# A change to a kernel

A Trainium2 kernel in Tile for eight cores. Each change is traced through the code before it is run; then its result is given, and at the end why.

## The inputs

From the reference program:

~~~python
kernel_name = 'mk_prb_d1_jaxref_r4_a3a1dd'
~~~

The reference program's inputs, by name, type and shape, before any split over the cores:

~~~text
L0_attn_x: bfloat16 [2, 2048, 256]
L0_attn_Wqk_t: bfloat16 [256, 256]
L0_attn_Wv_t: bfloat16 [256, 256]
L0_attn_Wo_t: bfloat16 [256, 256]
L0_attn_tau_t: bfloat16 [16, 1, 1]
L0_attn_Wqk_c: bfloat16 [256, 256]
L0_attn_Wv_c: bfloat16 [256, 256]
L0_attn_Wo_c: bfloat16 [256, 256]
L0_attn_tau_c: bfloat16 [8, 1, 1]
L0_attn_ln1_w: bfloat16 [256]
L0_attn_ln1_b: bfloat16 [256]
L0_attn_ln2_w: bfloat16 [256]
L0_attn_ln2_b: bfloat16 [256]
L0_attn_gamma1: bfloat16 [256]
L0_attn_gamma2: bfloat16 [256]
L0_ffn_router_W: bfloat16 [256, 8]
L0_ffn_router_b: bfloat16 [8]
L0_ffn_W1: bfloat16 [8, 256, 1024]
L0_ffn_b1: bfloat16 [8, 1024]
L0_ffn_W2: bfloat16 [8, 1024, 256]
L0_ffn_b2: bfloat16 [8, 256]
~~~

## The kernel

This version passes the check below. Lines that stand in the diff are not repeated here, as marked.

~~~python
import concourse.bass as bass
import concourse.tile as tile
from concourse import mybir
from concourse.masks import make_identity
dt = mybir.dt
BF, F32 = dt.bfloat16, dt.float32
A = mybir.AluOpType
AF = mybir.ActivationFunctionType
AX = mybir.AxisListType
EPS = 1e-5
ALL = [list(range(8))]
def input_shard_spec():
    head4 = ("core_b", "hbm")
    return {
        "L0_attn_Wqk_t": (None, head4),
        "L0_attn_Wv_t": (None, head4),
        "L0_attn_tau_t": (head4, None, None),
    }
def kernel(tc, ins, outs):
    nc = tc.nc
    V, S, G, PE, SY = nc.vector, nc.scalar, nc.gpsimd, nc.tensor, nc.sync
    out = outs[0]
    x = ins["L0_attn_x"]
    from contextlib import ExitStack
    es = ExitStack()
# ... lines 26 to 41 stand in the diff
        xt = [ct([128, 4, 256], BF, f"xt{P}") for P in range(4)]
        xv = x.rearrange("b (q c2 P t) d -> b P c2 t q d", q=4, c2=2, P=4, t=64)
        for P in range(4):
            for c2 in range(2):
                SY.dma_start(out=xt[P][64 * c2:64 * c2 + 64], in_=xv[bass.ds(bsel, 1), P, c2][0])
        xo = ct([128, 4, 256], BF, "xo")
        xv2 = x.rearrange("b (c P t) d -> b c t P d", c=8, P=4, t=64)
        for b in range(2):
            SY.dma_start(out=xo[64 * b:64 * b + 64], in_=xv2[b, bass.ds(pid, 1)][0])
        wq = ct([128, 2, 64], BF, "wq")
        S.dma_start(out=wq[:], in_=ins["L0_attn_Wqk_t"].rearrange("(k p) c -> p k c", p=128))
        wv = ct([128, 2, 64], BF, "wv")
        S.dma_start(out=wv[:], in_=ins["L0_attn_Wv_t"].rearrange("(k p) c -> p k c", p=128))
        vec8 = ct([8, 128], BF, "vec8")
        for i, n in enumerate(("ln1_w", "ln1_b", "ln2_w", "ln2_b")):
            S.dma_start(out=vec8[2 * i:2 * i + 2], in_=ins["L0_attn_" + n].rearrange("(k p) -> k p", p=128))
        tau4 = ct([128, 4], BF, "tau4")
        S.dma_start(out=tau4[:], in_=ins["L0_attn_tau_t"].rearrange("h a b -> (a b) h").broadcast_to([128, 4]))
        wo = ct([128, 4, 256], BF, "wo")
        G.memset(wo[:], 0.0)
        wov = ins["L0_attn_Wo_t"].rearrange("(R h d) c -> h d R c", h=4, d=16)
        for h in range(4):
            G.dma_start(out=wo[32 * h:32 * h + 16], in_=wov[h])
        gam1 = ct([128, 256], BF, "gam1")
        G.dma_start(out=gam1[:], in_=ins["L0_attn_gamma1"].rearrange("(o c) -> o c", o=1).broadcast_to([128, 256]))
        gam2 = ct([128, 256], BF, "gam2")
        G.dma_start(out=gam2[:], in_=ins["L0_attn_gamma2"].rearrange("(o c) -> o c", o=1).broadcast_to([128, 256]))
        wqc = ct([128, 2, 256], BF, "wqc")
        G.dma_start(out=wqc[:], in_=ins["L0_attn_Wqk_c"].rearrange("(k p) c -> p k c", p=128))
        wvc = ct([128, 2, 256], BF, "wvc")
        G.dma_start(out=wvc[:], in_=ins["L0_attn_Wv_c"].rearrange("(k p) c -> p k c", p=128))
        woc = ct([128, 2, 256], BF, "woc")
        G.dma_start(out=woc[:], in_=ins["L0_attn_Wo_c"].rearrange("(k p) c -> p k c", p=128))
        tauc = ct([128, 2], BF, "tauc")
        tcv = ins["L0_attn_tau_c"].rearrange("(v k) a b -> k (a b) v", k=4)
        for k in range(4):
            G.dma_start(out=tauc[32 * k:32 * k + 32], in_=tcv[k].broadcast_to([32, 2]), allow_slow_non_contiguous=True)
        rw = ct([128, 2, 8], BF, "rw")
        G.dma_start(out=rw[:], in_=ins["L0_ffn_router_W"].rearrange("(k p) c -> p k c", p=128))
        rb = ct([128, 8], BF, "rb")
        G.dma_start(out=rb[:], in_=ins["L0_ffn_router_b"].rearrange("(o c) -> o c", o=1).broadcast_to([128, 8]))
        b1r = ct([64, 128], BF, "b1r")
        G.dma_start(out=b1r[:], in_=ins["L0_ffn_b1"].rearrange("e (f p) -> (e f) p", p=128))
        b2 = ct([8, 256], BF, "b2")
        G.dma_start(out=b2[:], in_=ins["L0_ffn_b2"][:, :])
        idf = ct([128, 128], F32, "idf")
        make_identity(nc, idf[:])
        idb = ct([128, 128], BF, "idb")
        V.tensor_copy(idb[:], idf[:])
        zero1 = ct([128, 1], F32, "zero1")
        V.memset(zero1[:], 0.0)
        def rsq(out_ap, in_ap):
            t = wk.tile([128, 4], F32, name="rsqt")
            n = in_ap.shape[1]
            S.activation(t[:, 0:n], in_ap, AF.Ln)
            S.activation(out_ap, t[:, 0:n], AF.Exp, scale=-0.5)
        pv = miscb()
        PE.transpose(pv[:, 0:8], vec8[:], idb[0:8, 0:8])
        lnv = ct([128, 8], F32, "lnv")
        V.tensor_copy(lnv[:], pv[:, 0:8])
        def lnc(i, k):
            return lnv[:, 2 * i + k:2 * i + k + 1]
        stau = ct([128, 4], F32, "stau")
        V.tensor_scalar(stau[:], tau4[:], 1e-18, 0.5, op0=A.max, op1=A.mult)
        S.activation(stau[:], stau[:], AF.Ln)
        S.activation(stau[:], stau[:], AF.Exp, scale=0.5)
        wp = ct([128, 2, 128], BF, "wp")
        for k in range(2):
            V.scalar_tensor_tensor(
                wp[:, k, 0:64].rearrange("p (h d) -> p h d", d=16),
                wq[:, k, :].rearrange("p (h d) -> p h d", d=16), lnc(0, k),
                stau[:].unsqueeze(2).broadcast_to([128, 4, 16]), op0=A.mult, op1=A.mult)
            V.tensor_scalar(wp[:, k, 64:128], wv[:, k, :], lnc(0, k), None, op0=A.mult)
        lb1 = ct([128, 2, 128], BF, "lb1")
        lb2 = ct([128, 2, 128], BF, "lb2")
        for k in range(2):
            V.tensor_copy(lb1[:, k, :], lnc(1, k).broadcast_to([128, 128]))
            V.tensor_copy(lb2[:, k, :], lnc(3, k).broadcast_to([128, 128]))
        pb = misc()
        for k in range(2):
            PE.matmul(pb[:, 0:64], lhsT=lb1[:, k, :], rhs=wv[:, k, :], start=(k == 0), stop=(k == 1))
        vb = ct([128, 64], F32, "vb")
        V.tensor_copy(vb[:], pb[:, 0:64])
        LT, RT, VA = [], [], []
        for P in range(4):
            LT.append(ct([128, 512], BF, f"LT{P}"))
            RT.append(ct([128, 512], BF, f"RT{P}"))
            VA.append(ct([128, 4, 4, 32], BF, f"VA{P}"))
            G.memset(VA[P][:, :, :, 16:32], 1.0)
        Lx = [ct([128, 4, 4, 32], BF, f"Lx{i}") for i in range(2)]
        Rx = [ct([128, 4, 4, 32], BF, f"Rx{i}") for i in range(2)]
        for i in range(2):
            G.memset(Lx[i][:, :, :, 16:32], 0.0)
            G.memset(Rx[i][:, :, :, 16:32], 0.0)
            G.memset(Lx[i][:, :, :, 19:22], 1.0)
            G.memset(Rx[i][:, :, :, 16:19], 1.0)
        def prep(P):
            st = wk.tile([128, 4, 6], F32, name="st")
            mv = wk.tile([128, 4, 2], F32, name="mv")
            for q in range(4):
                V.bn_stats(st[:, q, :], xt[P][:, q, :])
# ... lines 143 to 173 stand in the diff
            V.tensor_scalar(Lv[:, :, 16], q2[:], -0.5, None, op0=A.mult)
            r1 = wk.tile([128, 16], F32, name="r1")
# ... lines 176 to 183 stand in the diff
            for q in range(4):
# ... lines 185 to 278 stand in the diff
        q0 = ct([128, 256], BF, "q0")
# ... lines 280 to 314 stand in the diff
                    PE.matmul(px[64 * b:64 * b + 64, 0:256], lhsT=rc[:, 4 * b + r, :], rhs=wo[:, r, :],
# ... lines 316 to 336 stand in the diff
            qf = wk.tile([128, 256], BF, name="qf")
# ... lines 338 to 350 stand in the diff
                    for k in range(4):
                        c0 = m * 128 + 32 * k
                        o0 = b * 64 + m * 32
# ... lines 354 to 381 stand in the diff
            cc.remote_dma_broadcast_einops(gr[:], gacc[:], remote_sem=sem, repeat="R p f -> S p R f")
            cc.wait_inc(sem, 16, acquire=[gr[:]])
        Gm = ct([128, 128], F32, "Gm")
        V.tensor_reduce(Gm[:], gr[:].rearrange("p r f -> p f r"), axis=AX.X, op=A.add)
        i32 = ct([128, 32], F32, "i32")
        V.tensor_copy(i32[0:32, :], idf[0:32, 0:32])
        for k in range(1, 4):
            V.tensor_copy(i32[32 * k:32 * k + 32, :], idf[32 * k:32 * k + 32, 32 * k:32 * k + 32])
        ones = ct([128, 128], F32, "ones")
        V.memset(ones[:], 0.0)
        for k in range(4):
            V.memset(ones[32 * k:32 * k + 32, 32 * k:32 * k + 32], 1.0)
        Gd = ct([128, 4, 32], F32, "Gd")
        G3 = Gm[:].rearrange("p (g d) -> p g d", d=32)
        V.tensor_tensor(Gd[:], G3, i32[:].unsqueeze(1).broadcast_to([128, 4, 32]), op=A.mult)
        pqd = misc()
        PE.matmul(pqd[:, 0:128], lhsT=ones[:], rhs=Gd[:].rearrange("p g d -> p (g d)"), start=True, stop=True)
        q2c = ct([128, 4], F32, "q2c")
        V.tensor_reduce(q2c[:], Gd[:], axis=AX.X, op=A.add)
        u = ct([128, 4, 32], F32, "u")
        V.scalar_tensor_tensor(u[:].rearrange("p g d -> p (g d)"), Gm[:], 2.0, pqd[:, 0:128], op0=A.mult, op1=A.subtract)
        V.tensor_tensor(u[:], u[:], q2c[:].unsqueeze(2).broadcast_to([128, 4, 32]), op=A.subtract)
        tcs = ct([128, 2], F32, "tcs")
        V.tensor_scalar(tcs[:], tauc[:], 2048.0 ** -0.5, None, op0=A.mult)
        for b in range(2):
            for m in range(2):
                V.tensor_scalar(u[:, 2 * b + m, :], u[:, 2 * b + m, :], tcs[:, m:m + 1], None, op0=A.mult)
        um = ct([128, 4], F32, "um")
        V.tensor_reduce(um[:], u[:], axis=AX.X, op=A.max)
        V.tensor_tensor(u[:], u[:], um[:].unsqueeze(2).broadcast_to([128, 4, 32]), op=A.subtract)
        S.activation(u[:], u[:], AF.Exp)
        us = ct([128, 4], F32, "us")
        V.tensor_reduce(us[:], u[:], axis=AX.X, op=A.add)
        ur = ct([128, 4], F32, "ur")
        V.reciprocal(ur[:], us[:])
        bd = ct([128, 4, 128], BF, "bd")
        V.memset(bd[:], 0.0)
        for k in range(4):
            sl = slice(32 * k, 32 * k + 32)
            V.tensor_tensor(bd[sl, :, sl], u[sl], ur[sl].unsqueeze(2).broadcast_to([32, 4, 32]), op=A.mult)
        T = ct([128, 4, 256], BF, "T")
        for b in range(2):
            pT = misc()
            for m in range(2):
                PE.matmul(pT[:, m * 256:m * 256 + 256], lhsT=bd[:, 2 * b + m, :], rhs=woc[:, m, :], start=True, stop=True)
            V.tensor_copy(T[:, 2 * b:2 * b + 2, :].rearrange("p m c -> p (m c)"), pT[:])
        fin = ct([128, 4, 256], BF, "fin")
        for P in range(4):
            pf = misc()
            for m in range(2):
                for b in range(2):
                    c0 = P * 128 + 64 * b
                    PE.matmul(pf[64 * b:64 * b + 64, 0:256], lhsT=vT[:, m, c0:c0 + 64], rhs=T[:, 2 * b + m, :],
                              start=(m == 0), stop=(m == 1), tile_position=(0, 64 * b))
            V.tensor_tensor(fin[:, P, :], pf[:, 0:256], base[:, P, :], op=A.add)
        fr = ct([128, 8, 1024], BF, "fr")
        with tc.collective(replica_groups=ALL, shared_outs=[fr[:]], sems=1) as cc:
            (sem,) = cc.sems
            cc.remote_dma_broadcast_einops(fr[:], fin[:].rearrange("p a c -> p (a c)"), remote_sem=sem, repeat="R p f -> S p R f")
            cc.wait_inc(sem, 16, acquire=[fr[:]])
        ov = out.rearrange("b (c P t) d -> b t c P d", c=8, P=4, t=64)
        for b in range(2):
            SY.dma_start(out=ov[b], in_=fr[64 * b:64 * b + 64].rearrange("p c (P d) -> p c P d", P=4))
~~~

## The check

Each version is built for the chip and then run in the instruction-level simulator with its race detector on. The run must end, and the outputs must be finite and agree with the reference within bounds. A version can fail by a data race, a semaphore race, a deadlock, NaN or inf, wrong values, a read of memory that it has not written, or a refusal by the build. The simulator fills memory that was never written with NaN and refuses most reads of bytes that still belong to an earlier tile. Tile gives a tile its slot at its first write; tiles of one tag take their slots in the order in which the code first writes them, while other ready work may be reordered; a deadlock over slots is found when the kernel is built. The race detector takes semaphore waits and drains, with what follows from them, as order. Queue order serves between TensorE's matmuls and transposes, except in the row-tile case below; on another engine it does not order a compute instruction's write after an earlier compute instruction's read, whatever the distance. It also counts as data races, when nothing orders them, two engines on one PSUM bank and 32-partition quadrant, reads included; two matmuls from different row tiles of one tiling mode into one bank and quadrant; and two Pool instructions in which different Q7 cores both read or both write the same 16 partitions, the cores being counted from each operand's start partition. A wait on an engine's compute instruction covers its earlier compute instructions. Most reads of SBUF or PSUM bytes last written under another tensor's name are refused, padding included.

## Change 1, to the kernel above

~~~diff
--- before.py
+++ after.py
@@ -26,16 +26,24 @@
     with es:
         cst = es.enter_context(tc.sbuf_pool(name="cst", bufs=1))
         wk = es.enter_context(tc.sbuf_pool(name="wk", bufs=2))
-        ep = es.enter_context(tc.sbuf_pool(name="ep", bufs=3))
-        sp_ = es.enter_context(tc.psum_pool(name="sps", bufs=2))
+        ep = es.enter_context(tc.sbuf_pool(name="ep", bufs=7))
+        wpl = es.enter_context(tc.sbuf_pool(name="wpl", bufs=6))
+        dr = es.enter_context(tc.tile_pool(name="dram", bufs=1, space=bass.MemoryType.DRAM))
+        sp_ = es.enter_context(tc.psum_pool(name="sps", bufs=3))
         op_ = es.enter_context(tc.psum_pool(name="ops", bufs=1))
-        mp_ = es.enter_context(tc.psum_pool(name="mps", bufs=3))
+        mp_ = es.enter_context(tc.psum_pool(name="mps", bufs=1))
         def ct(shape, dtype, name):
             return cst.tile(shape, dtype, name=name)
+        wide = [True]
         def misc():
-            return mp_.tile([128, 512], F32, name="misc", tag="misc")
+            if wide[0]:
+                return sp_.tile([128, 1024], F32, name="sm", tag="s")[:, 0:512]
+            return mp_.tile([128, 512], F32, name="misc", tag="misc")[:]
         def miscb():
-            return mp_.tile([128, 1024], BF, name="miscb", tag="misc")
+            if wide[0]:
+                return sp_.tile([128, 2048], BF, name="smb", tag="s")[:, 0:1024]
+            return mp_.tile([128, 1024], BF, name="miscb", tag="misc")[:]
+        es.enter_context(tc.manual_schedule(engines={mybir.EngineType.PE, mybir.EngineType.Activation}))
         S.preload_act_table_set("natural_log_exp_and_others")
         pid = SY.partition_id()
         bsel = pid // 4
@@ -143,31 +151,37 @@
                 V.bn_aggr(mv[:, q, :], st[:, q, :])
             sc = wk.tile([128, 4], F32, name="sc")
             V.tensor_scalar(sc[:], mv[:, :, 1], 1.0 + EPS, EPS * EPS + EPS, op0=A.mult, op1=A.add)
+            yield 1
             rsq(sc[:], sc[:])
             nm = wk.tile([128, 4], F32, name="nm")
             V.scalar_tensor_tensor(nm[:], mv[:, :, 0], -1.0, sc[:], op0=A.mult, op1=A.mult)
             z = wk.tile([128, 4, 256], BF, name="z")
             for q in range(4):
-                G.tensor_scalar(z[:, q, :], xt[P][:, q, :], sc[:, q:q + 1], nm[:, q:q + 1], op0=A.mult, op1=A.add)
+                (V if q % 2 else G).tensor_scalar(z[:, q, :], xt[P][:, q, :], sc[:, q:q + 1], nm[:, q:q + 1],
+                                                  op0=A.mult, op1=A.add)
+            yield 1
             pz = miscb()
             for q in range(4):
                 for k in range(2):
                     PE.transpose(pz[:, k * 512 + q * 128:k * 512 + q * 128 + 128], z[:, q, k * 128:k * 128 + 128], idb[:])
             zT = wk.tile([128, 2, 512], BF, name="zT")
-            V.tensor_copy(zT[:].rearrange("p k t -> p (k t)"), pz[:])
+            V.tensor_copy(zT[:].rearrange("p k t -> p (k t)"), pz)
+            yield 1
             pr = misc()
             for q in range(4):
                 for k in range(2):
                     PE.matmul(pr[:, q * 128:q * 128 + 128], lhsT=zT[:, k, q * 128:q * 128 + 128], rhs=wp[:, k, :],
                               start=(k == 0), stop=(k == 1))
-            prv = pr[:].rearrange("p (q c h d) -> p q c h d", q=4, c=2, h=4)
+            prv = pr.rearrange("p (q c h d) -> p q c h d", q=4, c=2, h=4)
             L, R = Lx[P % 2], Rx[P % 2]
             for q in range(4):
                 V.tensor_copy(L[:, q, :, 0:16], prv[:, q, 0])
+            for q in range(4):
                 V.tensor_tensor(VA[P][:, q, :, 0:16], prv[:, q, 1], vb[:].rearrange("p (h d) -> p h d", h=4), op=A.add)
             sq = wk.tile([128, 16, 16], F32, name="sq")
             Lv = L[:].rearrange("p q h d -> p (q h) d")
             Rv = R[:].rearrange("p q h d -> p (q h) d")
+            G.tensor_copy(Rv[:, :, 0:16], Lv[:, :, 0:16])
             V.tensor_tensor(sq[:], Lv[:, :, 0:16], Lv[:, :, 0:16], op=A.mult)
             q2 = wk.tile([128, 16], F32, name="q2")
             V.tensor_reduce(q2[:], sq[:], axis=AX.X, op=A.add)
@@ -176,8 +190,8 @@
             V.scalar_tensor_tensor(r1[:], q2[:], -0.5, Lv[:, :, 16], op0=A.mult, op1=A.subtract)
             V.tensor_copy(Lv[:, :, 17], r1[:])
             V.tensor_tensor(Lv[:, :, 18], r1[:], Lv[:, :, 17], op=A.subtract)
-            G.tensor_copy(Rv[:, :, 0:16], Lv[:, :, 0:16])
             V.tensor_copy(Rv[:, :, 19:22], Lv[:, :, 16:19])
+            yield 2
             pl = miscb()
             for q in range(4):
                 PE.transpose(pl[:, q * 128:q * 128 + 128], L[:, q].rearrange("p h d -> p (h d)"), idb[:])
@@ -185,94 +199,238 @@
                 PE.transpose(pl[:, 512 + q * 128:512 + q * 128 + 128], R[:, q].rearrange("p h d -> p (h d)"), idb[:])
             V.tensor_copy(LT[P][:], pl[:, 0:512])
             V.tensor_copy(RT[P][:], pl[:, 512:1024])
-        for P in range(4):
-            prep(P)
-        for R4 in range(4):
-            V.tensor_mul(wo[:, R4, :], wo[:, R4, :], gam1[:])
-        pb2 = misc()
-        for k in range(2):
-            PE.matmul(pb2[:, 0:256], lhsT=lb2[:, k, :], rhs=wqc[:, k, :], start=(k == 0), stop=(k == 1))
         qcb = ct([128, 256], F32, "qcb")
-        V.tensor_copy(qcb[:], pb2[:, 0:256])
-        pb3 = misc()
-        for m in range(2):
-            for k in range(2):
-                PE.matmul(pb3[:, m:m + 1], lhsT=wvc[:, k, m * 128:m * 128 + 128], rhs=lb2[:, k, 0:1],
-                          start=(k == 0), stop=(k == 1))
         vcb = ct([128, 2], F32, "vcb")
-        V.tensor_copy(vcb[:], pb3[:, 0:2])
         wqc2 = ct([128, 2, 256], BF, "wqc2")
         wvc2 = ct([128, 2, 256], BF, "wvc2")
-        for k in range(2):
-            V.tensor_scalar(wqc2[:, k, :], wqc[:, k, :], lnc(2, k), None, op0=A.mult)
-            V.tensor_scalar(wvc2[:, k, :], wvc[:, k, :], lnc(2, k), None, op0=A.mult)
-            V.tensor_mul(woc[:, k, :], woc[:, k, :], gam2[:])
-        st = wk.tile([128, 4, 6], F32, name="st")
-        mv = wk.tile([128, 4, 2], F32, name="mv")
-        for q in range(4):
-            V.bn_stats(st[:, q, :], xo[:, q, :])
-            V.bn_aggr(mv[:, q, :], st[:, q, :])
-        so = ct([128, 4], F32, "so")
-        V.tensor_scalar(so[:], mv[:, :, 1], EPS, None, op0=A.add)
-        rsq(so[:], so[:])
-        nmo = ct([128, 4], F32, "nmo")
-        V.scalar_tensor_tensor(nmo[:], mv[:, :, 0], -1.0, so[:], op0=A.mult, op1=A.mult)
+        def tailw():
+            for R4 in range(4):
+                V.tensor_mul(wo[:, R4, :], wo[:, R4, :], gam1[:])
+            pb2 = misc()
+            for k in range(2):
+                PE.matmul(pb2[:, 0:256], lhsT=lb2[:, k, :], rhs=wqc[:, k, :], start=(k == 0), stop=(k == 1))
+            V.tensor_copy(qcb[:], pb2[:, 0:256])
+            yield 1
+            pb3 = misc()
+            for m in range(2):
+                for k in range(2):
+                    PE.matmul(pb3[:, m:m + 1], lhsT=wvc[:, k, m * 128:m * 128 + 128], rhs=lb2[:, k, 0:1],
+                              start=(k == 0), stop=(k == 1))
+            V.tensor_copy(vcb[:], pb3[:, 0:2])
+            for k in range(2):
+                V.tensor_scalar(wqc2[:, k, :], wqc[:, k, :], lnc(2, k), None, op0=A.mult)
+                V.tensor_scalar(wvc2[:, k, :], wvc[:, k, :], lnc(2, k), None, op0=A.mult)
+                V.tensor_mul(woc[:, k, :], woc[:, k, :], gam2[:])
+        NB = 11
+        W1, W2 = ins["L0_ffn_W1"], ins["L0_ffn_W2"]
         xn = ct([128, 4, 256], F32, "xn")
-        for q in range(4):
-            V.tensor_scalar(xn[:, q, :], xo[:, q, :], so[:, q:q + 1], nmo[:, q:q + 1], op0=A.mult, op1=A.add)
+        xnb = ct([128, 4, 256], BF, "xnb")
         xnT = ct([128, 2, 512], F32, "xnT")
-        xnTb = ct([128, 2, 512], BF, "xnTb")
-        for k in range(2):
-            pt = misc()
-            for q in range(4):
-                PE.transpose(pt[:, q * 128:q * 128 + 128], xn[:, q, k * 128:k * 128 + 128], idf[:])
-            V.tensor_copy(xnT[:, k, :], pt[:])
-            G.tensor_copy(xnTb[:, k, :], xnT[:, k, :])
+        base = ct([128, 4, 256], F32, "base")
+        gate = ct([128, 4], F32, "gate")
+        posi = ct([128, 4], dt.int32, "posi")
+        b1T = ct([128, NB, 8], F32, "b1T")
+        exi = ct([128, 3], dt.int32, "exi")
+        XD = dr.tile([NB * 128, 256], BF, name="XD")
+        YD = dr.tile([NB * 128, 256], BF, name="YD")
+        zer = ct([128, NB * 256], BF, "zer")
+        G.memset(zer[:], 0.0)
+        XDv = XD[:].rearrange("(n p) d -> p n d", p=128)
+        YDv = YD[:].rearrange("(n p) d -> n p d", p=128)
+        SY.dma_start(out=XDv, in_=zer[:].rearrange("p (n d) -> p n d", d=256))
+        xg = ct([128, NB, 256], BF, "xg")
+        xgT = ct([128, NB, 2, 128], BF, "xgT")
+        i8 = ct([128, 8], F32, "i8")
+        rk = ct([128, 8], F32, "rk")
+        triu = ct([128, 128], BF, "triu")
+        oneb = ct([128, 128], BF, "oneb")
         rwf = ct([128, 2, 8], F32, "rwf")
-        V.tensor_copy(rwf[:], rw[:])
-        plg = misc()
-        for q in range(4):
+        G.iota(i8[:], pattern=[[1, 8]], base=0, channel_multiplier=0, allow_small_or_imprecise_dtypes=True)
+        G.iota(rk[:], pattern=[[-1, 8]], base=8, channel_multiplier=0, allow_small_or_imprecise_dtypes=True)
+        G.memset(oneb[:], 1.0)
+        G.affine_select(out=triu[:], in_=oneb[:], pattern=[[1, 128]], compare_op=A.is_gt, fill=0.0, base=0, channel_multiplier=-1)
+        wtiles = {}
+        def wload(n):
+            w1 = wpl.tile([128, 2, 1024], BF, name="w1", tag="w1")
+            w2 = wpl.tile([128, 8, 256], BF, name="w2", tag="w2")
+            if n < 8:
+                SY.dma_start(out=w1[:], in_=W1[n].rearrange("(k p) f -> p k f", p=128))
+                SY.dma_start(out=w2[:], in_=W2[n].rearrange("(f p) c -> p f c", p=128))
+            else:
+                r = SY.value_load(exi[0:1, n - 8:n - 7], min_val=0, max_val=7)
+                SY.dma_start(out=w1[:], in_=W1.rearrange("e (k p) f -> e p k f", p=128)[bass.ds(r, 1)][0])
+                SY.dma_start(out=w2[:], in_=W2.rearrange("e (f p) c -> e p f c", p=128)[bass.ds(r, 1)][0])
+            wtiles[n] = (w1, w2)
+        def b3(ap):
+            return ap.unsqueeze(2).broadcast_to([128, 4, 8])
+        def b4(ap):
+            return ap.unsqueeze(1).broadcast_to([128, 4, 8])
+        def router():
+            st = wk.tile([128, 4, 6], F32, name="st")
+            mv = wk.tile([128, 4, 2], F32, name="mv")
+            for q in range(4):
+                V.bn_stats(st[:, q, :], xo[:, q, :])
+                V.bn_aggr(mv[:, q, :], st[:, q, :])
+            so = ct([128, 4], F32, "so")
+            V.tensor_scalar(so[:], mv[:, :, 1], EPS, None, op0=A.add)
+            V.tensor_copy(rwf[:], rw[:])
+            yield 1
+            rsq(so[:], so[:])
+            nmo = ct([128, 4], F32, "nmo")
+            V.scalar_tensor_tensor(nmo[:], mv[:, :, 0], -1.0, so[:], op0=A.mult, op1=A.mult)
+            for q in range(4):
+                V.tensor_scalar(xn[:, q, :], xo[:, q, :], so[:, q:q + 1], nmo[:, q:q + 1], op0=A.mult, op1=A.add)
+            for q in range(4):
+                G.tensor_copy(xnb[:, q, :], xn[:, q, :])
+            yield 1
             for k in range(2):
-                PE.matmul(plg[:, q * 8:q * 8 + 8], lhsT=xnT[:, k, q * 128:q * 128 + 128], rhs=rwf[:, k, :],
-                          start=(k == 0), stop=(k == 1))
-        lg = ct([128, 4, 8], F32, "lg")
-        V.tensor_tensor(lg[:], plg[:, 0:32].rearrange("p (q e) -> p q e", e=8),
-                        rb[:].unsqueeze(1).broadcast_to([128, 4, 8]), op=A.add)
-        mx = ct([128, 4], F32, "mx")
-        V.tensor_reduce(mx[:], lg[:], axis=AX.X, op=A.max)
-        V.tensor_tensor(lg[:], lg[:], mx[:].unsqueeze(2).broadcast_to([128, 4, 8]), op=A.subtract)
-        eg = ct([128, 4, 8], F32, "eg")
-        S.activation(eg[:], lg[:], AF.Exp)
-        gs = ct([128, 4], F32, "gs")
-        V.tensor_reduce(gs[:], eg[:], axis=AX.X, op=A.add)
-        gate = ct([128, 4], F32, "gate")
-        V.reciprocal(gate[:], gs[:])
-        rk = ct([128, 8], F32, "rk")
-        G.iota(rk[:], pattern=[[-1, 8]], base=8, channel_multiplier=0, allow_small_or_imprecise_dtypes=True)
-        sc8 = ct([128, 4, 8], F32, "sc8")
-        V.scalar_tensor_tensor(sc8[:], lg[:], 0.0, rk[:].unsqueeze(1).broadcast_to([128, 4, 8]), op0=A.is_ge, op1=A.mult)
-        V.tensor_reduce(mx[:], sc8[:], axis=AX.X, op=A.max)
-        oh = ct([128, 4, 8], F32, "oh")
-        V.tensor_tensor(oh[:], sc8[:], mx[:].unsqueeze(2).broadcast_to([128, 4, 8]), op=A.is_equal)
-        gd = ct([128, 4, 8], F32, "gd")
-        V.tensor_tensor(gd[:], oh[:], gate[:].unsqueeze(2).broadcast_to([128, 4, 8]), op=A.mult)
-        pgt = misc()
-        for q in range(4):
-            PE.transpose(pgt[0:8, q * 128:q * 128 + 128], gd[:, q, :], idf[:])
-        gT = ct([8, 512], BF, "gT")
-        V.tensor_copy(gT[:], pgt[0:8, :])
-        base = ct([128, 4, 256], F32, "base")
-        for q in range(4):
-            pbb = misc()
-            PE.matmul(pbb[:, 0:256], lhsT=gT[:, q * 128:q * 128 + 128], rhs=b2[:], start=True, stop=True)
-            V.tensor_tensor(base[:, q, :], pbb[:, 0:256], xo[:, q, :], op=A.add)
-        pb1 = miscb()
-        PE.transpose(pb1[:, 0:64], b1r[:], idb[0:64, 0:64])
-        b1T = ct([128, 64], F32, "b1T")
-        V.tensor_copy(b1T[:], pb1[:, 0:64])
-        o_acc = []
-        recv, rsem = [], []
-        W1, W2 = ins["L0_ffn_W1"], ins["L0_ffn_W2"]
+                pt = misc()
+                for q in range(4):
+                    PE.transpose(pt[:, q * 128:q * 128 + 128], xn[:, q, k * 128:k * 128 + 128], idf[:])
+                V.tensor_copy(xnT[:, k, :], pt)
+                yield 1
+            plg = misc()
+            for q in range(4):
+                for k in range(2):
+                    PE.matmul(plg[:, q * 8:q * 8 + 8], lhsT=xnT[:, k, q * 128:q * 128 + 128], rhs=rwf[:, k, :],
+                              start=(k == 0), stop=(k == 1))
+            lg = ct([128, 4, 8], F32, "lg")
+            V.tensor_tensor(lg[:], plg[:, 0:32].rearrange("p (q e) -> p q e", e=8), b4(rb[:]), op=A.add)
+            mx = ct([128, 4], F32, "mx")
+            V.tensor_reduce(mx[:], lg[:], axis=AX.X, op=A.max)
+            V.tensor_tensor(lg[:], lg[:], b3(mx[:]), op=A.subtract)
+            sc8 = ct([128, 4, 8], F32, "sc8")
+            V.scalar_tensor_tensor(sc8[:], lg[:], 0.0, b4(rk[:]), op0=A.is_ge, op1=A.mult)
+            V.tensor_reduce(mx[:], sc8[:], axis=AX.X, op=A.max)
+            oh = ct([128, 4, 8], F32, "oh")
+            V.tensor_tensor(oh[:], sc8[:], b3(mx[:]), op=A.is_equal)
+            ohb = ct([128, 4, 8], BF, "ohb")
+            V.tensor_copy(ohb[:], oh[:])
+            yield 2
+            eg = ct([128, 4, 8], F32, "eg")
+            S.activation(eg[:], lg[:], AF.Exp)
+            gs = ct([128, 4], F32, "gs")
+            V.tensor_reduce(gs[:], eg[:], axis=AX.X, op=A.add)
+            V.reciprocal(gate[:], gs[:])
+            gd = ct([128, 4, 8], F32, "gd")
+            V.tensor_tensor(gd[:], oh[:], b3(gate[:]), op=A.mult)
+            pc = misc()
+            for q in range(4):
+                for q1_ in range(q + 1):
+                    PE.matmul(pc[:, q * 8:q * 8 + 8], lhsT=(triu if q1_ == q else oneb)[:], rhs=ohb[:, q1_, :],
+                              start=(q1_ == 0), stop=(q1_ == q))
+            for q in range(4):
+                PE.matmul(pc[:, 32:40], lhsT=oneb[:], rhs=ohb[:, q, :], start=(q == 0), stop=(q == 3))
+            cm = ct([128, 5, 8], F32, "cm")
+            V.tensor_copy(cm[:].rearrange("p a e -> p (a e)"), pc[:, 0:40])
+            cnt = cm[:, 4, :]
+            ext = ct([128, 8], F32, "ext")
+            V.tensor_scalar(ext[:], cnt, 128.0, None, op0=A.is_gt)
+            for th in (256.0, 384.0):
+                V.scalar_tensor_tensor(ext[:], cnt, th, ext[:], op0=A.is_gt, op1=A.add)
+            ob = ct([128, 9], F32, "ob")
+            V.memset(ob[:, 0:1], 0.0)
+            for e in range(8):
+                V.tensor_tensor(ob[:, e + 1:e + 2], ob[:, e:e + 1], ext[:, e:e + 1], op=A.add)
+            exf = ct([128, 3], F32, "exf")
+            t8 = ct([128, 3, 8], F32, "t8")
+            sel = ct([128, 3, 8], F32, "sel")
+            for k in range(3):
+                V.tensor_scalar(t8[:, k, :], ob[:, 1:9], float(k), None, op0=A.is_le)
+            V.tensor_reduce(exf[:], t8[:], axis=AX.X, op=A.add)
+            V.tensor_scalar(exf[:], exf[:], 7.0, None, op0=A.min)
+            V.tensor_copy(exi[:], exf[:])
+            V.tensor_tensor(sel[:], i8[:].unsqueeze(1).broadcast_to([128, 3, 8]),
+                            exf[:].unsqueeze(2).broadcast_to([128, 3, 8]), op=A.is_equal)
+            t4 = ct([128, 4, 8], F32, "t4")
+            pk = ct([128, 4, 4], F32, "pk")
+            V.tensor_tensor(t4[:], cm[:, 0:4, :], oh[:], op=A.mult)
+            V.tensor_reduce(pk[:, 0, :], t4[:], axis=AX.X, op=A.add)
+            V.tensor_tensor(t4[:], b4(ob[:, 0:8]), oh[:], op=A.mult)
+            V.tensor_reduce(pk[:, 1, :], t4[:], axis=AX.X, op=A.add)
+            V.tensor_tensor(t4[:], b4(i8[:]), oh[:], op=A.mult)
+            V.tensor_reduce(pk[:, 2, :], t4[:], axis=AX.X, op=A.add)
+            f1 = ct([128, 4], F32, "f1")
+            V.tensor_scalar(f1[:], pk[:, 0, :], 128.0, None, op0=A.is_ge)
+            g0 = ct([128, 4], F32, "g0")
+            V.tensor_copy(g0[:], f1[:])
+            for th in (256.0, 384.0):
+                V.scalar_tensor_tensor(f1[:], pk[:, 0, :], th, f1[:], op0=A.is_ge, op1=A.add)
+            bl = ct([128, 4], F32, "bl")
+            V.scalar_tensor_tensor(bl[:], f1[:], 7.0, pk[:, 1, :], op0=A.add, op1=A.add)
+            V.tensor_tensor(bl[:], bl[:], pk[:, 2, :], op=A.subtract)
+            V.tensor_tensor(bl[:], bl[:], g0[:], op=A.mult)
+            V.tensor_tensor(bl[:], bl[:], pk[:, 2, :], op=A.add)
+            V.tensor_tensor(bl[:], bl[:], f1[:], op=A.subtract)
+            V.scalar_tensor_tensor(bl[:], bl[:], 128.0, pk[:, 0, :], op0=A.mult, op1=A.add)
+            V.tensor_copy(posi[:], bl[:])
+            for q in range(4):
+                G.indirect_dma_start(out=XD[:], out_offset=bass.IndirectOffsetOnAxis(ap=posi[:, q:q + 1], axis=0),
+                                     in_=xnb[:, q, :], in_offset=None)
+            SY.dma_start(out=xg[:], in_=XDv)
+            for k in range(3):
+                wload(8 + k)
+            yield 2
+            pb1 = miscb()
+            PE.transpose(pb1[:, 0:64], b1r[:], idb[0:64, 0:64])
+            V.tensor_copy(b1T[:, 0:8, :].rearrange("p e f -> p (e f)"), pb1[:, 0:64])
+            tb = ct([128, 8, 8], F32, "tb")
+            for k in range(3):
+                V.tensor_tensor(tb[:], b1T[:, 0:8, :].rearrange("p e f -> p f e"),
+                                sel[:, k:k + 1, :].broadcast_to([128, 8, 8]), op=A.mult)
+                V.tensor_reduce(b1T[:, 8 + k, :], tb[:], axis=AX.X, op=A.add)
+            yield 1
+            pgt = misc()
+            for q in range(4):
+                PE.transpose(pgt[0:8, q * 128:q * 128 + 128], gd[:, q, :], idf[:])
+            gT = ct([8, 512], BF, "gT")
+            V.tensor_copy(gT[:], pgt[0:8, :])
+            yield 1
+            for q2_ in range(2):
+                pbb = misc()
+                for i in range(2):
+                    q = 2 * q2_ + i
+                    PE.matmul(pbb[:, i * 256:i * 256 + 256], lhsT=gT[:, q * 128:q * 128 + 128], rhs=b2[:], start=True, stop=True)
+                V.tensor_tensor(base[:, 2 * q2_:2 * q2_ + 2, :].rearrange("p q d -> p (q d)"), pbb,
+                                xo[:, 2 * q2_:2 * q2_ + 2, :].rearrange("p q d -> p (q d)"), op=A.add)
+                yield 1
+        def moe():
+            yield 7
+            for n0 in range(0, NB, 4):
+                nn = min(4, NB - n0)
+                px = miscb()
+                for n in range(nn):
+                    for k in range(2):
+                        PE.transpose(px[:, (2 * n + k) * 128:(2 * n + k) * 128 + 128],
+                                     xg[:, n0 + n, k * 128:k * 128 + 128], idb[:])
+                V.tensor_copy(xgT[:, n0:n0 + nn].rearrange("p n k t -> p (n k t)"), px[:, 0:nn * 256])
+                yield 1
+            for n in range(NB):
+                w1, w2 = wtiles[n]
+                hT = wk.tile([128, 8, 128], BF, name="hT")
+                for f4 in range(2):
+                    ph = misc()
+                    for f in range(4):
+                        for k in range(2):
+                            PE.matmul(ph[:, f * 128:f * 128 + 128], lhsT=w1[:, k, (4 * f4 + f) * 128:(4 * f4 + f) * 128 + 128],
+                                      rhs=xgT[:, n, k, :], start=(k == 0), stop=(k == 1))
+                    hb = wk.tile([128, 4, 128], BF, name="hb")
+                    V.tensor_tensor(hb[:], ph.rearrange("p (f t) -> p f t", f=4),
+                                    b1T[:, n, 4 * f4:4 * f4 + 4].unsqueeze(2).broadcast_to([128, 4, 128]), op=A.add)
+                    V.tensor_scalar(hT[:, 4 * f4:4 * f4 + 4, :], hb[:], 0.0, None, op0=A.max)
+                    yield 1
+                py = misc()
+                for f in range(8):
+                    PE.matmul(py[:, 0:256], lhsT=hT[:, f, :], rhs=w2[:, f, :], start=(f == 0), stop=(f == 7))
+                ys = wk.tile([128, 256], BF, name="ys")
+                V.tensor_copy(ys[:], py[:, 0:256])
+                SY.dma_start(out=YDv[n], in_=ys[:])
+                yield 1
+            for q in range(4):
+                yg = wk.tile([128, 256], BF, name="yg")
+                G.indirect_dma_start(out=yg[:], out_offset=None, in_=YD[:],
+                                     in_offset=bass.IndirectOffsetOnAxis(ap=posi[:, q:q + 1], axis=0))
+                V.scalar_tensor_tensor(base[:, q, :], yg[:], gate[:, q:q + 1], base[:, q, :], op0=A.mult, op1=A.add)
         vT = ct([128, 2, 512], BF, "vT")
         gacc = ct([128, 128], F32, "gacc")
         V.memset(gacc[:], 0.0)
@@ -280,35 +438,73 @@
         q1 = ct([128, 256], BF, "q1")
         G.memset(q0[:], 0.0)
         G.memset(q1[:], 0.0)
-        def attn(P):
-            O = op_.tile([128, 512], F32, name="O", tag="O")
-            for J in range(16):
-                JP, Jq = J // 4, J % 4
-                s = [sp_.tile([128, 1024], F32, name="s", tag="s") for _ in range(2)]
+        TPAIRS = []
+        TS = {pr_: ct([128, 4, 4, 4, 128], BF, "TS%d%d" % pr_) for pr_ in TPAIRS}
+        Scur, Ecur, Ocur = {}, {}, {}
+        steps = [(P, J) for P in range(4) for J in range(16) if (J // 4, P) not in TPAIRS]
+        def emit_S(k):
+            P, J = steps[k]
+            JP, Jq = J // 4, J % 4
+            s = [sp_.tile([128, 1024], F32, name="s", tag="s") for _ in range(2)]
+            for h in (2, 0, 3, 1):
+                PE.matmul(s[h // 2][:, (h % 2) * 512:(h % 2) * 512 + 512],
+                          lhsT=LT[JP][32 * h:32 * h + 32, Jq * 128:Jq * 128 + 128],
+                          rhs=RT[P][32 * h:32 * h + 32, :], start=True, stop=True, tile_position=(32 * h, 0))
+            Scur[k] = s
+        def emit_exp(k):
+            e = [ep.tile([128, 1024], BF, name="e", tag="e") for _ in range(2)]
+            for i in range(2):
+                S.activation(e[i][:], Scur[k][i][:], AF.Exp)
+            Ecur[k] = e
+        def emit_AV(k):
+            P, J = steps[k]
+            JP, Jq = J // 4, J % 4
+            first = k == 0 or steps[k - 1][0] != P
+            last = k == len(steps) - 1 or steps[k + 1][0] != P
+            if first:
+                Ocur[P] = op_.tile([128, 512], F32, name="O", tag="O")
+            O = Ocur[P]
+            src = [(Pi, b) for Pi in range(P) if (Pi, P) in TPAIRS for b in range(4)] if first else []
+            for h in range(4):
+                PE.matmul(O[32 * h:32 * h + 32, :], lhsT=VA[JP][:, Jq, h, :],
+                          rhs=Ecur[k][h // 2][:, (h % 2) * 512:(h % 2) * 512 + 512],
+                          start=first, stop=last and not src, tile_position=(0, 32 * h))
+            stored[P].extend(src)
+            m = len(stored[P]) if last else min(len(stored[P]), 1)
+            for i in range(m):
+                Pi, b = stored[P].pop(0)
                 for h in range(4):
-                    PE.matmul(s[h // 2][:, (h % 2) * 512:(h % 2) * 512 + 512],
-                              lhsT=LT[JP][32 * h:32 * h + 32, Jq * 128:Jq * 128 + 128],
-                              rhs=RT[P][32 * h:32 * h + 32, :], start=True, stop=True, tile_position=(32 * h, 0))
-                e = [ep.tile([128, 1024], BF, name="e", tag="e") for _ in range(2)]
-                for i in range(2):
-                    S.activation(e[i][:], s[i][:], AF.Exp)
-                for h in range(4):
-                    PE.matmul(O[32 * h:32 * h + 32, :], lhsT=VA[JP][:, Jq, h, :],
-                              rhs=e[h // 2][:, (h % 2) * 512:(h % 2) * 512 + 512],
-                              start=(J == 0), stop=(J == 15), tile_position=(0, 32 * h))
+                    PE.matmul(O[32 * h:32 * h + 32, :], lhsT=VA[Pi][:, b, h, :],
+                              rhs=TS[(Pi, P)][:, b, h].rearrange("p q j -> p (q j)"),
+                              start=False, stop=last and i == m - 1, tile_position=(0, 32 * h))
+        stored = {P: [] for P in range(4)}
+        def emit_T(k, half):
+            P, J = steps[k]
+            JP, Jq = J // 4, J % 4
+            tp = miscb()
+            for h in range(2):
+                for b in range(4):
+                    PE.transpose(tp[:, (4 * h + b) * 128:(4 * h + b) * 128 + 128],
+                                 Ecur[k][half][:, h * 512 + b * 128:h * 512 + b * 128 + 128], idb[:])
+            for h in range(2):
+                V.tensor_copy(TS[(P, JP)][:, :, 2 * half + h, Jq, :],
+                              tp[:, 512 * h:512 * h + 512].rearrange("p (b j) -> p b j", b=4))
+        def finish(P, rcs):
+            osb = wk.tile([128, 512], F32, name="osb")
+            V.tensor_copy(osb[:], Ocur[P][:])
             den = wk.tile([128, 512], F32, name="den")
-            V.stream_shuffle(den[:], O[:], [16 + i % 16 for i in range(32)])
+            V.stream_shuffle(den[:], osb[:], [16 + i % 16 for i in range(32)])
+            yield 1
             S.activation(den[:], den[:], AF.Ln)
             S.activation(den[:], den[:], AF.Exp, scale=-1.0)
             snd = ct([128, 512], BF, f"snd{P}")
-            V.tensor_tensor(snd[:], O[:], den[:], op=A.mult)
+            V.tensor_tensor(snd[:], osb[:], den[:], op=A.mult)
             rc = ct([128, 8, 64], BF, f"rc{P}")
             with tc.collective(replica_groups=ALL, shared_outs=[rc[:]], sems=1) as cc:
                 (sem,) = cc.sems
-                n = cc.remote_dma_broadcast_einops(rc[:], snd[:], remote_sem=sem, rearrange="R p (S t) -> S p R t")
+                cc.remote_dma_broadcast_einops(rc[:], snd[:], remote_sem=sem, rearrange="R p (S t) -> S p R t")
                 cc.wait_inc(sem, 16, acquire=[rc[:]])
-            return rc
-        def tail(P, rc):
+            yield 5
             px = misc()
             for r in range(4):
                 for b in range(2):
@@ -316,21 +512,24 @@
                               start=(r == 0), stop=(r == 3), tile_position=(0, 64 * b))
             x1 = wk.tile([128, 256], F32, name="x1")
             V.tensor_tensor(x1[:], px[:, 0:256], xn[:, P, :], op=A.add)
-            V.tensor_tensor(base[:, P, :], base[:, P, :], x1[:], op=A.add)
             st = wk.tile([128, 6], F32, name="st2")
             mv = wk.tile([128, 2], F32, name="mv2")
             V.bn_stats(st[:], x1[:])
             V.bn_aggr(mv[:], st[:])
             sc = wk.tile([128, 1], F32, name="sc2")
             V.tensor_scalar(sc[:], mv[:, 1:2], EPS, None, op0=A.add)
+            yield 1
             rsq(sc[:], sc[:])
             z2 = wk.tile([128, 256], BF, name="z2")
             V.tensor_scalar(z2[:], x1[:], mv[:, 0:1], sc[:], op0=A.subtract, op1=A.mult)
+            V.tensor_tensor(base[:, P, :], base[:, P, :], x1[:], op=A.add)
+            yield 1
             pt = miscb()
             for k in range(2):
                 PE.transpose(pt[:, k * 128:k * 128 + 128], z2[:, k * 128:k * 128 + 128], idb[:])
             z2T = wk.tile([128, 2, 128], BF, name="z2T")
             V.tensor_copy(z2T[:].rearrange("p k t -> p (k t)"), pt[:, 0:256])
+            yield 1
             pq = misc()
             for k in range(2):
                 PE.matmul(pq[:, 0:256], lhsT=z2T[:, k, :], rhs=wqc2[:, k, :], start=(k == 0), stop=(k == 1))
@@ -338,13 +537,7 @@
             V.tensor_tensor(qf[:], pq[:, 0:256], qcb[:], op=A.add)
             V.tensor_copy(q0[0:64, :], qf[0:64, :])
             V.tensor_copy(q1[64:128, :], qf[64:128, :])
-            pvv = misc()
-            for m in range(2):
-                for k in range(2):
-                    PE.matmul(pvv[:, m * 128:m * 128 + 128], lhsT=wvc2[:, k, m * 128:m * 128 + 128], rhs=z2T[:, k, :],
-                              start=(k == 0), stop=(k == 1))
-            for m in range(2):
-                V.tensor_scalar(vT[:, m, P * 128:P * 128 + 128], pvv[:, m * 128:m * 128 + 128], vcb[:, m:m + 1], None, op0=A.add)
+            yield 1
             pg = misc()
             for b, qb in enumerate((q0, q1)):
                 for m in range(2):
@@ -354,28 +547,65 @@
                         PE.matmul(pg[32 * k:32 * k + 32, o0:o0 + 32], lhsT=qb[:, c0:c0 + 32], rhs=qf[:, c0:c0 + 32],
                                   start=True, stop=True, tile_position=(0, 32 * k))
             V.tensor_tensor(gacc[:], gacc[:], pg[:, 0:128], op=A.add)
-        def moe(e):
-            w1 = wk.tile([128, 2, 1024], BF, name="w1")
-            SY.dma_start(out=w1[:], in_=W1[e].rearrange("(k p) f -> p k f", p=128))
-            w2 = wk.tile([128, 8, 256], BF, name="w2")
-            SY.dma_start(out=w2[:], in_=W2[e].rearrange("(f p) c -> p f c", p=128))
-            hT = wk.tile([128, 8, 512], BF, name="hT")
-            for f in range(8):
-                ph = misc()
+            yield 1
+            pvv = misc()
+            for m in range(2):
                 for k in range(2):
-                    PE.matmul(ph[:], lhsT=w1[:, k, f * 128:f * 128 + 128], rhs=xnTb[:, k, :], start=(k == 0), stop=(k == 1))
-                V.tensor_scalar(hT[:, f, :], ph[:], b1T[:, e * 8 + f:e * 8 + f + 1], 0.0, op0=A.add, op1=A.max)
-            for q in range(4):
-                py = misc()
-                for f in range(8):
-                    PE.matmul(py[:, 0:256], lhsT=hT[:, f, q * 128:q * 128 + 128], rhs=w2[:, f, :], start=(f == 0), stop=(f == 7))
-                V.scalar_tensor_tensor(base[:, q, :], py[:, 0:256], gd[:, q, e:e + 1], base[:, q, :], op0=A.mult, op1=A.add)
-        rcs = []
-        for P in range(4):
-            rcs.append(attn(P))
-            moe(2 * P)
-            moe(2 * P + 1)
-            tail(P, rcs[P])
+                    PE.matmul(pvv[:, m * 128:m * 128 + 128], lhsT=wvc2[:, k, m * 128:m * 128 + 128], rhs=z2T[:, k, :],
+                              start=(k == 0), stop=(k == 1))
+            for m in range(2):
+                V.tensor_scalar(vT[:, m, P * 128:P * 128 + 128], pvv[:, m * 128:m * 128 + 128], vcb[:, m:m + 1], None, op0=A.add)
+        lanes = []
+        def add(prio, g, ready):
+            lanes.append([prio, ready, g])
+            lanes.sort(key=lambda t: t[0])
+        def advance(k):
+            for ln in lanes:
+                if ln[1] <= k:
+                    try:
+                        d = next(ln[2])
+                        ln[1] = k + d
+                    except StopIteration:
+                        lanes.remove(ln)
+                    return True
+            return False
+        for _ in prep(0):
+            pass
+        for n in range(8):
+            wload(n)
+        wide[0] = False
+        add(0, prep(1), 0)
+        add(1, prep(2), 1)
+        add(2, prep(3), 4)
+        add(5, router(), 6)
+        add(6, tailw(), 8)
+        moe_added = False
+        emit_S(0)
+        NS = len(steps)
+        for k in range(NS):
+            P, J = steps[k]
+            emit_exp(k)
+            if k + 1 < NS:
+                emit_S(k + 1)
+            isT = (P, J // 4) in TPAIRS
+            advance(k)
+            emit_AV(k)
+            if isT:
+                emit_T(k, 0)
+                advance(k)
+                emit_T(k, 1)
+            else:
+                advance(k)
+            if not moe_added and not any(l[0] == 5 for l in lanes) and k > 6:
+                add(7, moe(), k)
+                moe_added = True
+            if k == NS - 1 or steps[k + 1][0] != P:
+                add(-1 if P < 3 else 10, finish(P, None), k)
+        wide[0] = True
+        k = NS
+        while lanes:
+            advance(k)
+            k += 1
         gr = ct([128, 8, 128], F32, "gr")
         with tc.collective(replica_groups=ALL, shared_outs=[gr[:]], sems=1) as cc:
             (sem,) = cc.sems
~~~

### Trace

1. The hunks, in order.
 - Pools: `ep` 3→7, new `wpl` bufs=6, a DRAM pool, `sps` 2→3, `mps` 3→1. `misc`/`miscb` take tag "s" while `wide[0]`. PE and Activation get a manual schedule.
 - `prep` becomes a generator with four yields; `z` is split over Vector and Pool; the `Rv` copy moves earlier.
 - `tailw`, `router` and `moe` become generators. Tokens are scattered to `XD` in 11 blocks of 128, run through experts, and gathered from `YD`.
 - Attention is cut into `emit_S`, `emit_exp`, `emit_AV`. `emit_T` and `stored` depend on `TPAIRS`, which is empty.
 - `finish` replaces the end of `attn` and `tail`, reads `osb` instead of PSUM, and takes the Gram work before `vT`.
 - A driver of prioritised lanes interleaves all of these.

2. PSUM space. An "s" tile is 1024×4 = 4096 bytes, two banks, so `sps` takes 6 banks, `ops` 1, `mps` 1. The sum is 8 of 8. The BF form `[128, 2048]` is also 4096 bytes. It fits.

3. SBUF space, in bytes, with 32-byte padding.
 - `cst` up to `vb`: 20704. `LT`, `RT`, `VA`, `Lx`, `Rx`: 16384, making 37088.
 - `qcb`, `vcb`, `wqc2`, `wvc2`: 3104, making 40192. `xn`, `xnb`, `xnT`, `base`: 14336, making 54528.
 - `gate`, `posi`, `b1T`, `exi`: 448; `zer`, `xg`, `xgT`: 16896; `i8`, `rk`, `triu`, `oneb`, `rwf`: 640. Sum 72512.
 - Router tiles 2880, making 75392. `vT`, `gacc`, `q0`, `q1`: 3584; `snd`, `rc`: 8192. Sum 87168.
 - The ending, `gr` to `ur`: 6432; `bd`, `T`, `fin`, `fr`: 21504. Sum 115104.
 - `wk` is about 16320 per buffer, twice: 32640. `ep` 7×2048 = 14336. `wpl` 6×(4096+4096) = 49152.
 - Total 211232. The Trainium skill's SBUF page leaves about 208 KiB, 212992, after the descriptor scratch. About 1.7 KiB remains, so no refusal follows from this sum.

4. Score slots. Step k holds two "s" tiles. `emit_S(k+1)` writes h=2 first, taking the third slot, then h=0, which needs a slot freed by an exp of step k. `emit_exp(k)` is written before `emit_S(k+1)` and, of the score tiles, needs only S(k). No cycle arises.
 The four row tiles h go to four different banks: `s[h // 2]` and the half `(h % 2) * 512`, 2048 bytes each. Across steps, a bank is reused only after its exp. No row-tile collision is seen.

5. `O` has one slot. When step 15 ends, `finish(0)` enters with priority -1. At k=16 `advance(16)` precedes `emit_AV(16)`, so `V.tensor_copy(osb[:], Ocur[P][:])` is written before the new `O` tile. One finish takes about 11 steps (yields 1, 5, 1, 1, 1, 1, 1), so the previous one is gone before the next is added. This closes.

6. Does every tile that `emit_S` reads get written earlier in the code? `steps` has all 64 pairs because `TPAIRS = []`. Step 4 is P=0, J=4, so JP=1, and `lhsT=LT[JP][32 * h:...]` reads `LT[1]`. The driver calls `emit_S(k + 1)` at k=3, before that trip's `advance` calls.
 The only writer of `LT[1]` is `V.tensor_copy(LT[P][:], pl[:, 0:512])`, in the last segment of `prep(1)`, after all four yields.

7. The lanes run by hand. Only `prep(0)` is drained before the loop; `add(0, prep(1), 0)` queues the next. `advance` performs one `next` and sets `ln[1] = k + d`.
 - k=0: `emit_exp(0)`, `emit_S(1)`. First advance: prep(1) segment 1, `yield 1`, ready 1. Second advance: prep(1) has ready 1 and prep(2) has ready 1, so nothing runs.
 - k=1: `emit_S(2)`. prep(1) segment 2 (`z`), ready 2. Then prep(2) segment 1.
 - k=2: `emit_S(3)`, still J=3, `LT[0]`. prep(1) segment 3 (`zT`), ready 3. Then prep(2) segment 2.
 - k=3: `emit_exp(3)`, then `emit_S(4)`, reading `LT[1]`. Only afterwards does prep(1) segment 4 run (`L`, `R`, `VA[1]`), `yield 2`, ready 5.
 - k=4: `emit_S(5)` reads `LT[1]` again. prep(1) is not ready; prep(2) segment 4 runs.
 - k=5: `emit_S(6)` reads `LT[1]` a third time; the first advance then runs segment 5, writing `LT[1]` and `RT[1]`.
 So three steps of score matmuls read `LT[1]` in program order before anything writes it.

8. Could something else rescue that read? `LT[1]` is a `ct` tile created in the printed lines, and no memset names it; the memsets there cover `VA`, `Lx` and `Rx`. Reordering cannot help either: dependencies follow the written order, so the later copy is a write after these reads, and PE is under the manual schedule. `LT[1]` has no first write, hence no slot, when the matmul of step 4 is traced.

9. The other blocks, for the size of the fault. prep(2) runs segments at k=1, 2, 3, 4, 6, and `emit_S(8)` comes at k=7: in time. prep(3) runs at k=4, 5, 6, 7, 9, and `emit_S(12)` comes at k=11: in time. `VA[1]` is written at k=3 and read by `emit_AV(4)` at k=4: in time. `RT[1]` is first read at k=15. Only `LT[1]` is late.

10. Weight slots. `wload(0..7)` wants 8 tiles of 6 slots; tiles 6 and 7 wait for expert blocks 0 and 1. These need `xg`, loaded on the same SP queue but written later. SP is not in the manual engine set, so the ready `xg` load may pass the waiting ones. No cycle is shown.

11. Routing. 512 tokens give at most three overflow blocks, matching NB = 11. The scatter has unique rows, each expert and rank giving one row. `XD` is zeroed first, and every `YDv[n]` is written before the gather. This closes.

12. Weighing. The slot and space questions close. The early read of `LT[1]` is certain on every schedule, because it is fixed by the Python order of `emit_S(4)` and segment 5 of `prep(1)`. The forecast is a read of memory never written, met at the first score matmul of J=4. If the read were not refused, NaN would be the alternative form; a build complaint over a tile without a slot is the other.

Verdict before the run: it reads memory that it has not written, or goes out of bounds (chance of passing: 4 in 100).

### Result

The version read memory that it had not written, or went out of bounds.

~~~text
concourse.bass_interp.WorkerFailure: Worker process crashed during simulation: 1 (exit code 1), 2 (exit code 1), 3 (exit code 1), 4 (exit code 1), 5 (exit code 1), 6 (exit code 1), 7 (exit code 1), 8 (exit code 1)
Worker 1 raised RuntimeError: Attempt to read data for sbuf tensor LT1_214 (id: 38) accessed memory that's uninitialized
(The other workers' errors are in this exception's `raised`, and on stderr.)
~~~

## Trying a fix

Steps 6 and 7 of the trace found this: the uninitialized sbuf tensor LT1_214 is `LT[1]`, read by `emit_S(4)` at k=3, while the last segment of `prep(1)` writes it only at k=5. All eight workers stop; draining `prep(1)` before the loop supplies the write.

~~~diff
--- before.py
+++ after.py
@@ -570,10 +570,10 @@
                     return True
             return False
-        for _ in prep(0):
-            pass
+        for i in range(2):
+            for _ in prep(i):
+                pass
         for n in range(8):
             wload(n)
         wide[0] = False
-        add(0, prep(1), 0)
         add(1, prep(2), 1)
         add(2, prep(3), 4)
~~~

`LT[1]`, `RT[1]` and `VA[1]` are now written before `emit_S(0)`. The lane of `prep(2)` still ends at k=6 before `emit_S(8)` at k=7, and that of `prep(3)` at k=9 before `emit_S(12)` at k=11. No tile is added, and `prep(1)` takes its PSUM from tag "s" as `prep(0)` does. The lanes keep every short-lived tile within its slots. What remains is a fault in the routing or the collectives that the early stop hid. Chance of passing: 77 in 100.

The patched version passed the check.

The run confirms that the early read of `LT[1]` was the fault and that the routing and the collectives hid no second one from the check; the patched version was not run on a chip. The patch cures the fault. It gives up the overlap of `prep(1)` with the first score steps, while `prep(2)` and `prep(3)` stay in lanes. Advancing `prep(1)` by only three segments before the loop would also be in time by the code; no run tested that.

## Why change 1 failed

The rule comes from the check and the message: most reads of SBUF or PSUM need a write of the same bytes before them in the written order. Dependencies follow that order, so a copy written later can only wait for the reads.

Before the change, `for P in range(4):` with `prep(P)` stood ahead of every `attn(P)`, so every block of `LT` was complete before any score matmul was written.

The scores would be wrong on hardware too: by the code's order, nothing makes those matmuls wait for the copy, so stale bytes enter the scores.

The trace in hindsight. Steps 6 and 7 decided it, and they hold.

Step 8 notes that `LT[1]` has no first write, and hence no slot, when the matmul of step 4 is traced. The copy in segment 5 is a later first write, and the message comes from the simulator, so the build had accepted the kernel all the same.

The build got through, so the doubts of steps 3 and 10 over space and weight slots are settled for the build; the patched version keeps those pools and `wload` calls. Step 12's alternatives, NaN or a build complaint, did not occur. Step 9's count for `prep(2)` and `prep(3)` fits the pass, since both stay in lanes in the patched version.

To carry over. When straight-line preparation becomes generators advanced by a step counter, run the driver by hand and compare the step at which each tile's write is emitted, in whichever segment it stands, with the step that first reads it, including reads emitted one step ahead.
